# A change to a kernel

A Trainium2 kernel in Tile for eight cores. Each change is traced through the code before it is run; then its result is given, and at the end why.

## The reference

~~~python
import numpy as np
import jax
import jax.numpy as jnp
def _softmax(x, axis=-1):
    return jax.nn.softmax(x, axis=axis)
def _gelu(x):
    return jax.nn.gelu(x, approximate=True)
def _silu(x):
    return jax.nn.silu(x)
def _sigmoid(x):
    return jax.nn.sigmoid(x)
def _layernorm(x, axis=-1, eps=1e-05):
    m = jnp.mean(x, axis=axis, keepdims=True)
    v = jnp.var(x, axis=axis, keepdims=True)
    return (x - m) / jnp.sqrt(v + eps)
def _scatter_add(tgt, idx, src, axis=0):
    return tgt.at[idx].add(src)
def _segment_sum(src, seg, n):
    return jax.ops.segment_sum(src, seg, n)
kernel_name = 'mk_seq_postln_d1_jaxref_r4_e8eba2'
def setup_float32(seed: int=0):
    np.random.seed(seed)
    _w = jnp.asarray
    def _L0_attn_setup():
        import jax, jax.numpy as jnp
        import numpy as np
        B, N, D, BS = (2, 1024, 512, 64)
        def rms_norm(x):
            eps = jnp.asarray(jnp.finfo(x.dtype).eps, x.dtype)
            return x * jax.lax.rsqrt(jnp.mean(x * x, axis=-1, keepdims=True) + eps)
        def la_kernel(q, k, v, bs):
            b, n, d = q.shape
            T = n // bs
            qc = q.reshape(b, T, bs, d).transpose(1, 0, 2, 3)
            kc = k.reshape(b, T, bs, d).transpose(1, 0, 2, 3)
            vc = v.reshape(b, T, bs, d).transpose(1, 0, 2, 3)
            mask = jnp.tril(jnp.ones((bs, bs), q.dtype))
            def step(kv, qkv):
                qt, kt, vt = qkv
                s = jnp.einsum('bid,bjd->bij', qt, kt) * mask
                ot = jnp.einsum('bij,bjd->bid', s, vt) + jnp.einsum('bid,bde->bie', qt, kv)
                kv = kv + jnp.einsum('bjd,bje->bde', kt, vt)
                return (kv, ot)
            kv0 = jnp.zeros((b, d, d), q.dtype)
            _, o = jax.lax.scan(step, kv0, (qc, kc, vc))
            return o.transpose(1, 0, 2, 3).reshape(b, n, d)
        key = jax.random.key(0)
        ks = jax.random.split(key, 6)
        scale = 0.02
        x = jax.random.normal(ks[0], (B, N, D), jnp.float32)
        Wq = jax.random.normal(ks[1], (D, D), jnp.float32) * scale
        Wk = jax.random.normal(ks[2], (D, D), jnp.float32) * scale
        Wv = jax.random.normal(ks[3], (D, D), jnp.float32) * scale
        Wg = jax.random.normal(ks[4], (D, D), jnp.float32) * scale
        Wp = jax.random.normal(ks[5], (D, D), jnp.float32) * scale
        return {'x': x, 'Wq': Wq, 'Wk': Wk, 'Wv': Wv, 'Wg': Wg, 'Wp': Wp}
    _L0_attn_in = _L0_attn_setup()
    def _L0_ffn_setup():
        import jax, jax.numpy as jnp
        import numpy as np
        D_MODEL = 512
        D_EXPERT = 2048
        EPS = 1e-08
        def ternary_quant(w):
            scale = jnp.mean(jnp.abs(w)) + EPS
            q = jnp.clip(jnp.round(w / scale), -1.0, 1.0) * scale
            return w + jax.lax.stop_gradient(q - w)
        key = jax.random.key(0)
        k_x, k_up, k_gate, k_down = jax.random.split(key, 4)
        std_in = 1.0 / np.sqrt(D_MODEL)
        std_exp = 1.0 / np.sqrt(D_EXPERT)
        return {'x': jax.random.normal(k_x, (4, 512, D_MODEL), dtype=jnp.float32), 'W_up': jax.random.normal(k_up, (D_EXPERT, D_MODEL), dtype=jnp.float32) * std_in, 'W_gate': jax.random.normal(k_gate, (D_EXPERT, D_MODEL), dtype=jnp.float32) * std_in, 'W_down': jax.random.normal(k_down, (D_MODEL, D_EXPERT), dtype=jnp.float32) * std_exp}
    _L0_ffn_in = _L0_ffn_setup()
    _d = {'L0_attn_x': _L0_attn_in['x'], 'L0_attn_Wq': _L0_attn_in['Wq'], 'L0_attn_Wk': _L0_attn_in['Wk'], 'L0_attn_Wv': _L0_attn_in['Wv'], 'L0_attn_Wg': _L0_attn_in['Wg'], 'L0_attn_Wp': _L0_attn_in['Wp'], 'L0_ffn_W_up': _L0_ffn_in['W_up'], 'L0_ffn_W_gate': _L0_ffn_in['W_gate'], 'L0_ffn_W_down': _L0_ffn_in['W_down']}
    _x0 = _d['L0_attn_x']
    _d['L0_attn_x'] = jax.random.normal(jax.random.fold_in(jax.random.key(0), 1), (1, 4096, 512), dtype=_x0.dtype)
    del _x0
    return _d
def reference_float32(L0_attn_x, L0_attn_Wq, L0_attn_Wk, L0_attn_Wv, L0_attn_Wg, L0_attn_Wp, L0_ffn_W_up, L0_ffn_W_gate, L0_ffn_W_down):
    def _L0_attn_ref(x, Wq, Wk, Wv, Wg, Wp):
        import jax, jax.numpy as jnp
        import numpy as np
        B, N, D, BS = (2, 1024, 512, 64)
        def rms_norm(x):
            eps = jnp.asarray(jnp.finfo(x.dtype).eps, x.dtype)
            return x * jax.lax.rsqrt(jnp.mean(x * x, axis=-1, keepdims=True) + eps)
        def la_kernel(q, k, v, bs):
            b, n, d = q.shape
            T = n // bs
            qc = q.reshape(b, T, bs, d).transpose(1, 0, 2, 3)
            kc = k.reshape(b, T, bs, d).transpose(1, 0, 2, 3)
            vc = v.reshape(b, T, bs, d).transpose(1, 0, 2, 3)
            mask = jnp.tril(jnp.ones((bs, bs), q.dtype))
            def step(kv, qkv):
                qt, kt, vt = qkv
                s = jnp.einsum('bid,bjd->bij', qt, kt) * mask
                ot = jnp.einsum('bij,bjd->bid', s, vt) + jnp.einsum('bid,bde->bie', qt, kv)
                kv = kv + jnp.einsum('bjd,bje->bde', kt, vt)
                return (kv, ot)
            kv0 = jnp.zeros((b, d, d), q.dtype)
            _, o = jax.lax.scan(step, kv0, (qc, kc, vc))
            return o.transpose(1, 0, 2, 3).reshape(b, n, d)
        xn = rms_norm(x)
        q = jax.nn.silu(jnp.einsum('bnd,od->bno', xn, Wq))
        k = jax.nn.silu(jnp.einsum('bnd,od->bno', xn, Wk))
        v = jax.nn.silu(jnp.einsum('bnd,od->bno', xn, Wv))
        g = jax.nn.sigmoid(jnp.einsum('bnd,od->bno', xn, Wg))
        o = la_kernel(q, k, v, BS) * g
        return jnp.einsum('bnd,od->bno', o, Wp)
    def _L0_ffn_ref(x, W_up, W_gate, W_down):
        import jax, jax.numpy as jnp
        import numpy as np
        D_MODEL = 512
        D_EXPERT = 2048
        EPS = 1e-08
        def ternary_quant(w):
            scale = jnp.mean(jnp.abs(w)) + EPS
            q = jnp.clip(jnp.round(w / scale), -1.0, 1.0) * scale
            return w + jax.lax.stop_gradient(q - w)
        wu = ternary_quant(W_up)
        wg = ternary_quant(W_gate)
        wd = ternary_quant(W_down)
        up = jnp.einsum('bsd,ed->bse', x, wu)
        gate = jnp.einsum('bsd,ed->bse', x, wg)
        hidden = jax.nn.silu(up) * gate
        return jnp.einsum('bse,de->bsd', hidden, wd)
    x = L0_attn_x
    x = _layernorm(x + _L0_attn_ref(x, L0_attn_Wq, L0_attn_Wk, L0_attn_Wv, L0_attn_Wg, L0_attn_Wp), axis=-1)
    x = _layernorm(x + _L0_ffn_ref(x, L0_ffn_W_up, L0_ffn_W_gate, L0_ffn_W_down), axis=-1)
    return x
_drawn_inputs = setup_float32
def setup_float32(seed=0):
    import zlib
    import numpy as np
    out = dict(_drawn_inputs(seed))
    spreads = {}
    factors = {}
    for name, (base, spread) in spreads.items():
        noise = np.random.default_rng([zlib.crc32(name.encode()), seed]).standard_normal(out[name].shape)
        drawn = base * np.exp(spread * noise) if base else spread * noise
        out[name] = jnp.asarray(drawn.astype(out[name].dtype))
    for name, factor in factors.items():
        out[name] = (out[name] * factor).astype(out[name].dtype)
    return out
def setup_inputs():
    return {k: jnp.asarray(v).astype(jnp.bfloat16) for k, v in setup_float32(0).items()}
def reference(**inputs):
    out = reference_float32(**{k: v.astype(jnp.float32) for k, v in inputs.items()})
    return jax.tree.map(lambda v: v.astype(jnp.bfloat16), out)
~~~

## The kernel

This version passes the check below.

~~~python
from contextlib import ExitStack
import concourse.bass as bass
import concourse.tile as tile
from concourse import mybir
from concourse.libnrt import PhysicalAddress, get_dma_mask_from_physical, logical_to_physical_core_id
AF = mybir.ActivationFunctionType
ALU = mybir.AluOpType
AX = mybir.AxisListType
ET = mybir.EngineType
F32 = mybir.dt.float32
BF16 = mybir.dt.bfloat16
I32 = mybir.dt.int32
MESH = ("core_a", "core_b", "hbm")
GROUPS = [list(range(8))]
RMS_EPS = 1.1920928955078125e-07
LN_EPS = 1e-5
Q_EPS = 1e-8
MAGIC = float(0x5F3759DF)
def input_shard_spec():
    return {
        "L0_attn_x": (None, MESH, None),
        "L0_attn_Wg": (("core_a", "core_b"), "hbm"),
        "L0_attn_Wp": (("core_a", "core_b"), "hbm"),
        "L0_ffn_W_up": (MESH, None),
        "L0_ffn_W_gate": (MESH, None),
        "L0_ffn_W_down": (None, MESH),
    }
def kernel(tc, ins, outs):
    nc = tc.nc
    x_d = ins["L0_attn_x"]
    out_d = outs[0]
    P = 128
    H = 256
    with (
        tc.sbuf_pool(name="sb", bufs=1) as sb,
        tc.sbuf_pool(name="wk", bufs=2) as wk,
        tc.psum_pool(name="ptp", bufs=2) as ptp,
        tc.psum_pool(name="pmm", bufs=6) as pmm,
        tc.manual_schedule(engines={ET.PE, ET.Activation, ET.DVE, ET.SP, ET.Pool}),
        ExitStack() as stack,
    ):
        def S(shape, dt, name, tag=None):
            return sb.tile(shape, dt, name=name, tag=tag or name)
        def mm_tile():
            return pmm.tile([P, 512], F32, name="mm")
        def tp_tile():
            return ptp.tile([P, 1024], BF16, name="tp")
        xT = S([P, 4, 512], BF16, "xT")
        wT = {n: S([P, 4, 512], BF16, f"w{n}T") for n in "kvq"}
        gp_nat = S([P, 2, 256], BF16, "gp_nat")
        gp_loc = S([P, 2, 2, P], BF16, "gp_loc")
        ugT = S([P, 2, 4, 256], BF16, "ugT")
        dT = S([P, 2, 512], BF16, "dT")
        x_sb = S([P, 4, 512], BF16, "x_sb")
        xv = x_d[0].rearrange("(t p) d -> p t d", p=P)
        nc.sync.dma_start(out=x_sb[:, 0:2, :], in_=xv[:, 0:2, :])
        for c in (0, H):
            nc.sync.dma_start_transpose(out=wT["k"][:, :, c : c + H], in_=ins["L0_attn_Wk"][c : c + H, :])
        nc.sync.dma_start_transpose(out=xT[:, :, H:512], in_=x_d[0][H:512, :])
        nc.sync.dma_start_transpose(out=wT["v"][:], in_=ins["L0_attn_Wv"][:, :])
        nc.sync.dma_start(out=x_sb[:, 2:4, :], in_=xv[:, 2:4, :])
        nc.sync.dma_start_transpose(out=wT["q"][:], in_=ins["L0_attn_Wq"][:, :])
        nc.sync.dma_start_transpose(out=ugT[:, 0], in_=ins["L0_ffn_W_up"][:, :])
        nc.sync.dma_start_transpose(out=ugT[:, 1], in_=ins["L0_ffn_W_gate"][:, :])
        nc.sync.dma_start_transpose(out=dT[:], in_=ins["L0_ffn_W_down"][:, :])
        warm = S([P, 512], BF16, "warm")
        nc.vector.memset(warm[:], 0.0)
        tiny = S([P, 1], F32, "tiny")
        nc.vector.memset(tiny[:], 1.0)
        eps = S([P, 1], F32, "eps")
        nc.vector.memset(eps[:], LN_EPS)
        eps4 = S([P, 1], F32, "eps4")
        nc.vector.memset(eps4[:], 4.0 * LN_EPS)
        nc.scalar.activation(out=tiny[:], in_=tiny[:], func=AF.Silu)
        ident = S([P, P], BF16, "ident")
        nc.gpsimd.memset(ident[:], 1.0)
        nc.gpsimd.affine_select(out=ident[:], in_=ident[:], compare_op=ALU.is_equal, fill=0.0, base=0, pattern=[[1, P]], channel_multiplier=-1)
        ident2 = S([P, P], BF16, "ident2")
        nc.vector.tensor_scalar(out=ident2[:], in0=ident[:], scalar1=2.0, scalar2=None, op0=ALU.mult)
        ones = S([P, P], BF16, "ones")
        nc.vector.memset(ones[:], 1.0)
        c_red = S([P, 16], F32, "c_red")
        nc.vector.memset(c_red[:], 1.0 / (16.0 * 1048576.0))
        c_one = S([16, P], F32, "c_one")
        nc.vector.memset(c_one[:], 1.0)
        sc_loc = S([16, 4], F32, "sc_loc")
        nc.vector.memset(sc_loc[:], 0.0)
        cmask = S([P, 3 * P], BF16, "cmask")
        sc_all = S([16, 8, 4], F32, "sc_all")
        gp_all = [S([P, 8, 2, P], BF16, f"{n}_all") for n in "gp"]
        ug_loc = [S([P, 1024], BF16, f"ug_loc{i}") for i in range(2)]
        ug_all = [S([P, 8, 1024], BF16, f"ug_all{i}") for i in range(2)]
        dn_loc = S([P, 1024], BF16, "dn_loc")
        dn_all = S([P, 8, 1024], BF16, "dn_all")
        kv_loc = S([P, 2048], BF16, "kv_loc")
        kv_rcv = S([P, 2048], BF16, "kv_rcv")
        pf_loc = S([P, 2048], BF16, "pf_loc")
        pf_rcv = S([P, 2048], BF16, "pf_rcv")
        o_loc = [S([P, 512], BF16, f"o_loc{t}") for t in range(4)]
        o_rcv = [S([P, 7, 512], BF16, f"o_rcv{t}") for t in range(4)]
        nc.gpsimd.memset(cmask[:], 1.0)
        for b in (0, 2):
            nc.gpsimd.affine_select(out=cmask[:, b * P : (b + 1) * P], in_=cmask[:, b * P : (b + 1) * P], compare_op=ALU.is_ge, fill=0.0, base=0, pattern=[[1, P]], channel_multiplier=-1)
        nc.gpsimd.memset(pf_loc[:, 0:H], 0.0)
        def ln_mv(parts):
            mv = wk.tile([P, 2], F32, name="mv")
            st = wk.tile([P, len(parts), 6], F32, name="st", tag=f"st{len(parts)}")
            for j, z in enumerate(parts):
                nc.vector.bn_stats(out=st[:, j, :], in_=z)
            nc.vector.bn_aggr(out=mv[:], in_=st[:].rearrange("p a b -> p (a b)"))
            return mv
        def ln_rstd(mv, e):
            y = wk.tile([P, 1], F32, name="y")
            nc.scalar.activation(out=y[:], in_=mv[:, 1:2], func=AF.Abs_reciprocal_sqrt, bias=e[:])
            return y
        def ln_nmr(mv, y):
            nb = wk.tile([P, 1], F32, name="nb")
            nc.vector.scalar_tensor_tensor(out=nb[:], in0=mv[:, 0:1], scalar=-1.0, in1=y[:], op0=ALU.mult, op1=ALU.mult)
            return nb
        def ln_dve(out, z, mv, y):
            nc.vector.tensor_scalar(out=out, in0=z, scalar1=mv[:, 0:1], scalar2=y[:], op0=ALU.subtract, op1=ALU.mult)
        def ln_act(out, z, nb, y):
            nc.scalar.activation(out=out, in_=z, func=AF.Identity, scale=y[:], bias=nb[:])
        def tr4(dst_tile, srcs):
            for i, s in enumerate(srcs):
                nc.tensor.transpose(dst_tile[:, i * P : (i + 1) * P], s, ident[:])
        def evac(eng, out, in_):
            if eng == "a":
                nc.scalar.copy(out=out, in_=in_)
            else:
                nc.vector.tensor_copy(out=out, in_=in_)
        wps = mm_tile()
        def warm_up(n):
            for _ in range(n):
                nc.tensor.matmul(wps[:], lhsT=warm[:, 0:P], rhs=warm[:], start=True, stop=True)
        warm_up(5)
        ss = S([P, 4], F32, "ss")
        msq = S([P, 4], F32, "msq")
        rx = S([P, 4], F32, "rx")
        k_sb = S([P, 4, 512], BF16, "k_sb")
        v_sb = S([P, 4, 512], BF16, "v_sb")
        def x_sq(t):
            junk = wk.tile([P, 512], BF16, name="junk")
            nc.scalar.activation(out=junk[:], in_=x_sb[:, t, :], func=AF.Square, scale=512.0**-0.5, accum_out=ss[:, t : t + 1])
        def x_bn(t):
            st = wk.tile([P, 6], F32, name="st_x")
            mv = wk.tile([P, 2], F32, name="mv_x")
            nc.vector.bn_stats(out=st[:], in_=x_sb[:, t, :])
            nc.vector.bn_aggr(out=mv[:], in_=st[:])
            nc.vector.scalar_tensor_tensor(out=ss[:, t : t + 1], in0=mv[:, 0:1], scalar=mv[:, 0:1], in1=mv[:, 1:2], op0=ALU.mult, op1=ALU.add)
        def x_r(h):
            c = slice(2 * h, 2 * h + 2)
            w = wk.tile([P, 2], F32, name="rs_t")
            nc.vector.tensor_scalar(out=msq[:, c], in0=ss[:, c], scalar1=RMS_EPS, scalar2=None, op0=ALU.add)
            nc.vector.tensor_scalar(out=rx[:, c].bitcast(I32), in0=msq[:, c].bitcast(I32), scalar1=-0.5, scalar2=MAGIC, op0=ALU.mult, op1=ALU.add)
            for _ in range(2):
                nc.vector.tensor_tensor(out=w[:], in0=rx[:, c], in1=rx[:, c], op=ALU.mult)
                nc.vector.scalar_tensor_tensor(out=w[:], in0=w[:], scalar=-0.5, in1=msq[:, c], op0=ALU.mult, op1=ALU.mult)
                nc.vector.scalar_tensor_tensor(out=rx[:, c], in0=w[:], scalar=1.5, in1=rx[:, c], op0=ALU.add, op1=ALU.mult)
        def proj(nm, t):
            ps = mm_tile()
            for kd in range(4):
                nc.tensor.matmul(ps[:], lhsT=xT[:, kd, t * P : (t + 1) * P], rhs=wT[nm][:, kd, :], start=kd == 0, stop=kd == 3)
            return ps
        def silu(dst, t, ps):
            nc.scalar.activation(out=dst[:, t, :], in_=ps[:], func=AF.Silu, scale=rx[:, t : t + 1])
        def x_tr(t):
            tp = tp_tile()
            tr4(tp, [x_sb[:, t, kd * P : (kd + 1) * P] for kd in range(4)])
            nc.vector.tensor_copy(out=xT[:, :, t * P : (t + 1) * P], in_=tp[:, 0:512].rearrange("p (k n) -> p k n", k=4))
        x_sq(0)
        x_sq(1)
        x_tr(0)
        x_tr(1)
        kp = [mm_tile() for _ in range(4)]
        def k_proj(t, lo, hi):
            for kd in range(4):
                nc.tensor.matmul(kp[t][:, lo:hi], lhsT=xT[:, kd, t * P : (t + 1) * P], rhs=wT["k"][:, kd, lo:hi], start=kd == 0, stop=kd == 3)
        for c in (0, H):
            for t in (0, 1):
                k_proj(t, c, c + H)
        x_r(0)
        for t in (2, 3):
            k_proj(t, 0, 512)
        for t in (0, 1):
            silu(k_sb, t, kp[t])
        for i, n in enumerate("gp"):
            nc.scalar.dma_start(out=gp_nat[:, i, :], in_=ins[f"L0_attn_W{n}"][:, :])
        x_sq(2)
        x_bn(3)
        x_r(1)
        vp = [proj("v", 0), proj("v", 1)]
        for t in (0, 1):
            silu(v_sb, t, vp[t])
        for t in (2, 3):
            silu(k_sb, t, kp[t])
        kT = S([P, 4, 4, P], BF16, "kT", tag="wkT")
        nc.sync.dma_start_transpose(out=kT[:].rearrange("p t k n -> p (t k) n"), in_=k_sb[:].rearrange("p t d -> p (t d)"))
        dg = S([P, 512], BF16, "dg")
        rb = S([P, 512], BF16, "rb")
        xnT = S([P, 4, 512], BF16, "xnT")
        for t in range(4):
            nc.vector.tensor_scalar(out=dg[:, t * P : (t + 1) * P], in0=ident[:], scalar1=rx[:, t : t + 1], scalar2=None, op0=ALU.mult)
        vp += [proj("v", 2), proj("v", 3)]
        for t in (2, 3):
            silu(v_sb, t, vp[t])
        gtp = tp_tile()
        tr4(gtp, [gp_nat[:, i, k * P : (k + 1) * P] for i in range(2) for k in range(2)])
        rps = mm_tile()
        nc.tensor.matmul(rps[:], lhsT=ones[:], rhs=dg[:], start=True, stop=True)
        nc.vector.tensor_copy(out=rb[:], in_=rps[:])
        for kd in range(4):
            nc.vector.tensor_tensor(out=xnT[:, kd, :], in0=xT[:, kd, :], in1=rb[:], op=ALU.mult)
        kva = S([P, 2048], BF16, "kva")
        def kv_half(h):
            for kd in range(4):
                ps = mm_tile()
                for t in (2 * h, 2 * h + 1):
                    nc.tensor.matmul(ps[:], lhsT=k_sb[:, t, kd * P : (kd + 1) * P], rhs=v_sb[:, t, :], start=t == 2 * h, stop=t == 2 * h + 1)
                sl = slice(kd * 512, (kd + 1) * 512)
                if h == 0:
                    nc.scalar.copy(out=kva[:, sl], in_=ps[:])
                else:
                    nc.vector.tensor_tensor(out=kv_loc[:, sl], in0=ps[:], in1=kva[:, sl], op=ALU.add)
        ssw = S([P, 3], F32, "ssw")
        def abs_sum(i, w):
            nc.vector.tensor_reduce(out=ssw[:, i : i + 1], in_=w.rearrange("p a b -> p (a b)"), axis=AX.X, op=ALU.add, apply_absolute_value=True)
        nc.vector.tensor_copy(out=gp_loc[:].rearrange("p a k o -> p (a k o)"), in_=gtp[:, 0:512])
        cc = stack.enter_context(tc.collective(
            replica_groups=GROUPS,
            shared_outs=[sc_all[:], gp_all[0][:], gp_all[1][:], ug_all[0][:], ug_all[1][:], dn_all[:], kv_rcv[:], pf_rcv[:], *[o[:] for o in o_rcv]],
            sems=12,
        ))
        sem = list(cc.sems)
        def bcast(dst, src, s, **kw):
            inc = cc.remote_dma_broadcast_einops(dst, src, remote_sem=sem[s], **kw)
            cc.wait_inc(sem[s], inc, acquire=[dst])
        kv_half(0)
        kv_half(1)
        bcast(kv_rcv[:], kv_loc[:], 2, rearrange="R p (S f) -> S p (R f)", sizes={"S": 8})
        bcast(gp_all[0][:].rearrange("p r k o -> p r (k o)"), gp_loc[:, 0].rearrange("p k o -> p (k o)"), 0, repeat="R p f -> S p R f")
        for i, w in enumerate((ugT[:, 0], ugT[:, 1], dT[:])):
            abs_sum(i, w)
        def tern(eng, dst, src, i):
            pos = wk.tile([P, 4, P], BF16, name="pos", tag=f"pos{eng is nc.gpsimd}")
            neg = wk.tile([P, 4, P], BF16, name="neg", tag=f"neg{eng is nc.gpsimd}")
            eng.tensor_scalar(out=pos[:], in0=src, scalar1=thr[:, i : i + 1], scalar2=None, op0=ALU.is_gt)
            eng.tensor_scalar(out=neg[:], in0=src, scalar1=nthr[:, i : i + 1], scalar2=None, op0=ALU.is_lt)
            eng.tensor_tensor(out=dst, in0=pos[:], in1=neg[:], op=ALU.subtract)
        qT = S([P, 4, 512], BF16, "qT")
        tg = S([P, 4, 512], BF16, "tg")
        def proj_t(i, ot):
            ps = mm_tile()
            for kd in range(4):
                w = wT["q"][:, kd, ot * P : (ot + 1) * P] if i == 0 else gp_all[0][:, 2 * ot + kd // 2, kd % 2, :]
                nc.tensor.matmul(ps[:], lhsT=w, rhs=xnT[:, kd, :], start=kd == 0, stop=kd == 3)
            if i == 0:
                nc.scalar.activation(out=qT[:, ot, :], in_=ps[:], func=AF.Silu)
            else:
                nc.scalar.activation(out=tg[:, ot, :], in_=ps[:], func=AF.Tanh, scale=0.5)
        for ot in range(4):
            proj_t(0, ot)
        sps = [mm_tile(), mm_tile()]
        for kds in ((0, 1, 2), (3,)):
            for h in range(2):
                b = h * H
                for kd in kds:
                    nc.tensor.matmul(sps[h][:, 0:H], lhsT=kT[:, 2 * h, kd, :], rhs=qT[:, kd, b : b + H], start=kd == 0, stop=False)
                    nc.tensor.matmul(sps[h][:, H : H + P], lhsT=kT[:, 2 * h + 1, kd, :], rhs=qT[:, kd, b + P : b + H], start=False, stop=kd == 3)
        sh1 = S([P, 8, H], BF16, "sh1", tag="og0")
        sh2 = S([P, 8, H], BF16, "sh2", tag="wvT")
        kr = kv_rcv[:].rearrange("p (r f) -> p r f", r=8)
        pl = pf_loc[:].rearrange("p (r f) -> p r f", r=8)
        nc.vector.tensor_copy(out=sh1[:, 0], in_=kr[:, 0])
        nc.vector.tensor_tensor(out=sh1[:, 1:7], in0=kr[:, 1:7], in1=kr[:, 0:6], op=ALU.add)
        nc.vector.tensor_copy(out=pl[:, 1:3], in_=sh1[:, 0:2])
        scp = mm_tile()
        nc.tensor.matmul(scp[:16, 0:3], lhsT=c_red[:], rhs=ssw[:], start=True, stop=True)
        nc.vector.tensor_copy(out=sc_loc[:, 0:3], in_=scp[:16, 0:3])
        bcast(sc_all[:], sc_loc[:], 1, repeat="R p c -> S p R c")
        nc.vector.tensor_tensor(out=sh2[:, 2:7], in0=sh1[:, 2:7], in1=sh1[:, 0:5], op=ALU.add)
        nc.vector.tensor_copy(out=pl[:, 3:5], in_=sh2[:, 2:4])
        nc.vector.tensor_tensor(out=pl[:, 5:6], in0=sh2[:, 4:5], in1=kr[:, 0:1], op=ALU.add)
        nc.vector.tensor_tensor(out=pl[:, 6:7], in0=sh2[:, 5:6], in1=sh1[:, 1:2], op=ALU.add)
        nc.vector.tensor_tensor(out=pl[:, 7:8], in0=sh2[:, 6:7], in1=sh2[:, 2:3], op=ALU.add)
        bcast(pf_rcv[:], pf_loc[:], 3, rearrange="R p (S f) -> S p (R f)", sizes={"S": 8})
        bcast(gp_all[1][:].rearrange("p r k o -> p r (k o)"), gp_loc[:, 1].rearrange("p k o -> p (k o)"), 7, repeat="R p f -> S p R f")
        sT = []
        for h in range(2):
            s = S([P, 3 * P], BF16, f"sT{h}")
            nc.vector.tensor_tensor(out=s[:], in0=sps[h][:, 0 : 3 * P], in1=cmask[:], op=ALU.mult)
            sT.append(s)
        for ot in range(3):
            proj_t(1, ot)
        sbp = mm_tile()
        nc.tensor.matmul(sbp[:, 0:32], lhsT=c_one[:], rhs=sc_all[:].rearrange("p r c -> p (r c)"), start=True, stop=True)
        scl = S([P, 4], F32, "scl")
        thr = S([P, 4], F32, "thr")
        nthr = S([P, 4], F32, "nthr")
        sgd = S([P, 1], F32, "sgd")
        nc.vector.tensor_reduce(out=scl[:], in_=sbp[:, 0:32].rearrange("p (r c) -> p c r", c=4), axis=AX.X, op=ALU.add)
        nc.vector.tensor_scalar(out=scl[:], in0=scl[:], scalar1=Q_EPS, scalar2=None, op0=ALU.add)
        nc.vector.tensor_scalar(out=thr[:], in0=scl[:], scalar1=0.5, scalar2=None, op0=ALU.mult)
        nc.vector.tensor_scalar(out=nthr[:], in0=scl[:], scalar1=-0.5, scalar2=None, op0=ALU.mult)
        nc.vector.tensor_tensor(out=sgd[:], in0=scl[:, 1:2], in1=scl[:, 2:3], op=ALU.mult)
        def ug_tern(eng, et):
            for i in range(2):
                tern(eng, ug_loc[et][:, i * 512 : (i + 1) * 512].rearrange("p (k e) -> p k e", k=4), ugT[:, i, :, et * P : (et + 1) * P], i)
            bcast(ug_all[et][:], ug_loc[et][:], 4 + et, repeat="R p f -> S p R f")
        ug_tern(nc.vector, 0)
        ug_tern(nc.gpsimd, 1)
        proj_t(1, 3)
        nc.scalar.activation(out=tiny[:], in_=tiny[:], func=AF.Abs_reciprocal_sqrt)
        og = S([P, 4, 512], BF16, "og", tag="kv_loc")
        pf2 = S([P, 2048], BF16, "pf2")
        po = {}
        def pv(h, *prs):
            for pr in prs:
                ps = mm_tile()
                po[h, pr] = ps
                for e2 in range(2):
                    et = 2 * pr + e2
                    c = e2 * H
                    nc.tensor.matmul(ps[:, c : c + H], lhsT=v_sb[:, 2 * h, et * P : (et + 1) * P], rhs=sT[h][:, 0:H], start=e2 == 0, stop=False)
                    nc.tensor.matmul(ps[:, c + P : c + H], lhsT=v_sb[:, 2 * h + 1, et * P : (et + 1) * P], rhs=sT[h][:, H : H + P], start=False, stop=False)
        def inter(h, pr):
            st = (pf_rcv, pf2)[h]
            ps = po[h, pr]
            for e2 in range(2):
                et = 2 * pr + e2
                c = e2 * H
                for kd in range(4):
                    nc.tensor.matmul(ps[:, c : c + H], lhsT=st[:, kd * 512 + et * P : kd * 512 + (et + 1) * P], rhs=qT[:, kd, h * H : (h + 1) * H], start=False, stop=e2 == 1 and kd == 3)
        def gate(h, pr):
            nc.vector.scalar_tensor_tensor(
                out=og[:, 2 * pr : 2 * pr + 2, h * H : (h + 1) * H],
                in0=tg[:, 2 * pr : 2 * pr + 2, h * H : (h + 1) * H],
                scalar=1.0,
                in1=po[h, pr][:].rearrange("p (e n) -> p e n", e=2),
                op0=ALU.add,
                op1=ALU.mult,
            )
        x1 = S([P, 4, 512], BF16, "x1")
        x1T = S([P, 4, 512], BF16, "x1T")
        zp = [None] * 4
        def out_proj(t, *ets):
            if 0 in ets:
                zp[t] = mm_tile()
                if t == 1:
                    nc.tensor.matmul(zp[t][:], lhsT=ident2[:], rhs=x_sb[:, t, :], start=True, stop=False)
            for et in ets:
                nc.tensor.matmul(zp[t][:], lhsT=og[:, et, t * P : (t + 1) * P], rhs=gp_all[1][:, et // 2 :: 2, et % 2, :], start=t != 1 and et == 0, stop=et == 3)
        def resid(t):
            z = wk.tile([P, 512], F32, name="z")
            nc.vector.scalar_tensor_tensor(out=z[:], in0=x_sb[:, t, :], scalar=2.0, in1=zp[t][:], op0=ALU.mult, op1=ALU.add)
            return z
        def x1_tr(t, eng):
            tp = tp_tile()
            tr4(tp, [x1[:, t, kd * P : (kd + 1) * P] for kd in range(4)])
            evac(eng, x1T[:, :, t * P : (t + 1) * P], tp[:, 0:512].rearrange("p (k n) -> p k n", k=4))
        pv(0, 0, 1)
        for pr in range(2):
            inter(0, pr)
            gate(0, pr)
        nc.vector.tensor_tensor(out=pf2[:], in0=pf_rcv[:], in1=kva[:], op=ALU.add)
        pv(1, 0)
        out_proj(0, 0, 1, 2, 3)
        out_proj(1, 0, 1, 2, 3)
        z0 = resid(0)
        mv0 = ln_mv([z0[:]])
        y0 = ln_rstd(mv0, eps4)
        mv1 = ln_mv([zp[1][:]])
        nb0 = ln_nmr(mv0, y0)
        ln_act(x1[:, 0, :], z0[:], nb0, y0)
        y1 = ln_rstd(mv1, eps4)
        pv(1, 1)
        inter(1, 0)
        gate(1, 0)
        nb1 = ln_nmr(mv1, y1)
        ln_act(x1[:, 1, :], zp[1][:], nb1, y1)
        inter(1, 1)
        gate(1, 1)
        x1_tr(0, "a")
        out_proj(2, 0, 1)
        out_proj(3, 0, 1)
        x1_tr(1, "a")
        out_proj(2, 2, 3)
        out_proj(3, 2, 3)
        z2 = resid(2)
        z3 = resid(3)
        mv2 = ln_mv([z2[:]])
        y2 = ln_rstd(mv2, eps4)
        mv3 = ln_mv([z3[:]])
        y3 = ln_rstd(mv3, eps4)
        ln_dve(x1[:, 2, :], z2[:], mv2, y2)
        ln_dve(x1[:, 3, :], z3[:], mv3, y3)
        hT = [S([P, 4, 512], BF16, f"hT{i}", tag=n) for i, n in enumerate(("wkT", "wvT", "xT", "xnT"))]
        def up_gate(j, lo, hi):
            R, et = j % 8, j // 8
            n = hi - lo
            pu = mm_tile()
            if n <= H:
                pg, gu = pu[:, n : 2 * n], pu[:, 0:n]
            else:
                pg_ = mm_tile()
                pg, gu = pg_[:, 0:n], pu[:, 0:n]
            for i, ps in enumerate((gu, pg)):
                for kd in range(4):
                    off = (i * 4 + kd) * P
                    nc.tensor.matmul(ps, lhsT=ug_all[et][:, R, off : off + P], rhs=x1T[:, kd, lo:hi], start=kd == 0, stop=kd == 3)
            su = wk.tile([P, 512], BF16, name="su")
            nc.scalar.activation(out=su[:, 0:n], in_=gu, func=AF.Silu, scale=scl[:, 0:1])
            nc.vector.scalar_tensor_tensor(out=hT[j // 4][:, j % 4, lo:hi], in0=pg, scalar=sgd[:], in1=su[:, 0:n], op0=ALU.mult, op1=ALU.mult)
        NA = 8
        def a_blk(i, k, g):
            return hT[2 * (1 - k) + g][:, :, i * P : (i + 1) * P]
        def b_blk(k, n):
            c = (1 - k) * 512 + n * H
            return dn_all[:, :, c : c + H]
        A_SUM = [(7, (0, 1), (1, 1), ALU.subtract), (5, (0, 0), (0, 1), ALU.add), (1, (0, 0), (1, 1), ALU.add), (2, (1, 0), (1, 1), ALU.add), (6, (1, 0), (0, 0), ALU.subtract)]
        B_SUM = [(3, (0, 1), (1, 1), ALU.subtract), (4, (1, 0), (0, 0), ALU.subtract), (1, (0, 0), (1, 1), ALU.add), (7, (1, 0), (1, 1), ALU.add), (6, (0, 0), (0, 1), ALU.add)]
        sap = [S([P, 2, 8, P], BF16, f"sa{i}", tag=n) for i, n in enumerate(("k_sb", "x_sb", "pf_loc"))]
        sa = {r[0]: sap[i // 2][:, i % 2] for i, r in enumerate(A_SUM)}
        sbm = {r[0]: S([P, 8, H], BF16, f"sb{r[0]}", tag=n) for r, n in zip(B_SUM, ("qT", "tg", "v_sb", "kva", "pf2"))}
        def a_sum(i):
            m, p, q, op = A_SUM[i]
            for g in range(2):
                nc.vector.tensor_tensor(out=sa[m][:, 4 * g : 4 * g + 4], in0=a_blk(*p, g), in1=a_blk(*q, g), op=op)
        def b_sum(i):
            m, p, q, op = B_SUM[i]
            nc.vector.tensor_tensor(out=sbm[m][:], in0=b_blk(*p), in1=b_blk(*q), op=op)
        def st_a(m, k):
            if m in (3, 4):
                return a_blk(0 if m == 3 else 1, 0 if m == 3 else 1, k // 4)[:, k % 4, :]
            return sa[m][:, k]
        def st_b(m, k):
            if m in (2, 5):
                return b_blk(0 if m == 2 else 1, 0 if m == 2 else 1)[:, k, :]
            return sbm[m][:, k, :]
        for j in range(NA - 1):
            up_gate(j, 0, H)
        x1_tr(2, "d")
        x1_tr(3, "a")
        up_gate(NA - 1, 0, H)
        for et in range(2):
            tern(nc.vector, dn_loc[:, et * 512 : (et + 1) * 512].rearrange("p (k e) -> p k e", k=4), dT[:, et].rearrange("p (k e) -> p k e", k=4), 2)
        bcast(dn_all[:], dn_loc[:], 6, repeat="R p f -> S p R f")
        for j in range(NA, 16):
            up_gate(j, 0, 512)
            if 10 <= j < 15:
                b_sum(j - 10)
        for j in range(NA):
            up_gate(j, H, 512)
            if j < 5:
                a_sum(j)
        def down(ps, t, lo, hi, first):
            for n, j in enumerate(range(16)):
                R, et = j % 8, j // 8
                nc.tensor.matmul(ps, lhsT=hT[j // 4][:, j % 4, t * P : (t + 1) * P], rhs=dn_all[:, R, et * 512 + lo : et * 512 + hi], start=first and n == 0, stop=n == 15)
        nc.scalar.activation(out=tiny[:], in_=tiny[:], func=AF.Abs_reciprocal_sqrt)
        def strassen(m):
            ps = mm_tile()
            for k in range(8):
                nc.tensor.matmul(ps[:, 0:H], lhsT=st_a(m, k), rhs=st_b(m, k), start=k == 0, stop=k == 7)
            return ps[:, 0:H]
        ov = out_d[0].rearrange("(r t p) d -> t p r d", r=8, p=P)
        def send(t):
            s = sem[8 + t]
            for arm in tc.SwitchCoreId([ET.Pool, ET.SP], n=512):
                rank = arm.logical % 8
                phys = [logical_to_physical_core_id(arm.logical - rank + r, node_id_4=arm.node_id_4, trn_type="TRN2") for r in range(8)]
                masks = [get_dma_mask_from_physical(phys[r], phys[0]) for r in range(8)]
                if rank == 0:
                    nc.sync.dma_start(out=ov[t][:, 0, :], in_=o_loc[t][:])
                    cc.wait_inc(s, sum(m.bit_count() for m in masks[1:]), acquire=[o_rcv[t][:]])
                    nc.sync.dma_start(out=ov[t][:, 1:8, :], in_=o_rcv[t][:])
                else:
                    to = PhysicalAddress.from_phys(phys[0], node_id=arm.node_id_4)
                    cc.remote_dma(o_rcv[t][:, rank - 1, :], o_loc[t][:], remote_sem=s, pid=to.pnc, routing_id=to.rid, dma_engine_mask=masks[rank])
        za = wk.tile([P, 512], F32, name="z")
        zb = wk.tile([P, 512], F32, name="z")
        za1, za2, zb1, zb2 = za[:, 0:H], za[:, H:512], zb[:, 0:H], zb[:, H:512]
        def acc(out, a, b, op=ALU.add):
            nc.vector.tensor_tensor(out=out, in0=a, in1=b, op=op)
        def finish(t, z):
            mv = ln_mv([z])
            y = ln_rstd(mv, eps)
            ln_dve(o_loc[t][:], z, mv, y)
            send(t)
        m = strassen(3)
        acc(za2, x1[:, 0, H:512], m)
        acc(zb2, x1[:, 1, H:512], m)
        m = strassen(4)
        acc(za1, x1[:, 0, 0:H], m)
        acc(zb1, x1[:, 1, 0:H], m)
        m = strassen(5)
        acc(za1, za1, m, ALU.subtract)
        acc(za2, za2, m)
        m = strassen(1)
        acc(za1, za1, m)
        acc(zb2, zb2, m)
        m = strassen(7)
        acc(za1, za1, m)
        finish(0, za[:])
        m = strassen(2)
        acc(zb1, zb1, m)
        acc(zb2, zb2, m, ALU.subtract)
        m = strassen(6)
        acc(zb2, zb2, m)
        finish(1, zb[:])
        ps = mm_tile()
        down(ps[:], 2, 0, 512, True)
        z = wk.tile([P, 512], F32, name="z")
        acc(z[:], ps[:], x1[:, 2, :])
        finish(2, z[:])
        C = 384
        zc = wk.tile([P, C], F32, name="zc")
        ps = mm_tile()
        down(ps[:, 0:C], 3, 0, C, True)
        acc(zc[:], ps[:, 0:C], x1[:, 3, 0:C])
        ps = mm_tile()
        nc.tensor.matmul(ps[:, 0 : 512 - C], lhsT=ident[:], rhs=x1[:, 3, C:512], start=True, stop=False)
        down(ps[:, 0 : 512 - C], 3, C, 512, False)
        mv = ln_mv([zc[:], ps[:, 0 : 512 - C]])
        y = ln_rstd(mv, eps)
        nb = ln_nmr(mv, y)
        ln_act(o_loc[3][:, C:512], ps[:, 0 : 512 - C], nb, y)
        ln_dve(o_loc[3][:, 0:C], zc[:], mv, y)
        send(3)
~~~

## The check

Each version is built for the chip and then run in the instruction-level simulator with its race detector on. The run must end, and the outputs must be finite and agree with the reference within bounds. A version can fail by a data race, a semaphore race, a deadlock, NaN or inf, wrong values, a read of memory that it has not written, or a refusal by the build. The simulator fills memory that was never written with NaN and refuses most reads of bytes that still belong to an earlier tile. Tile gives a tile its slot at its first write; tiles of one tag take their slots in the order in which the code first writes them, while other ready work may be reordered; a deadlock over slots is found when the kernel is built.

## Change 1, to the kernel above

~~~diff
--- before.py
+++ after.py
@@ -48,7 +48,8 @@
         xT = S([P, 4, 512], BF16, "xT")
         wT = {n: S([P, 4, 512], BF16, f"w{n}T") for n in "kvq"}
         gp_nat = S([P, 2, 256], BF16, "gp_nat")
-        gp_loc = S([P, 2, 2, P], BF16, "gp_loc")
+        g_loc = S([P, 264], BF16, "g_loc")
+        p_loc = S([P, 256], BF16, "p_loc")
         ugT = S([P, 2, 4, 256], BF16, "ugT")
         dT = S([P, 2, 512], BF16, "dT")
         x_sb = S([P, 4, 512], BF16, "x_sb")
@@ -79,15 +80,11 @@
         nc.vector.tensor_scalar(out=ident2[:], in0=ident[:], scalar1=2.0, scalar2=None, op0=ALU.mult)
         ones = S([P, P], BF16, "ones")
         nc.vector.memset(ones[:], 1.0)
-        c_red = S([P, 16], F32, "c_red")
-        nc.vector.memset(c_red[:], 1.0 / (16.0 * 1048576.0))
-        c_one = S([16, P], F32, "c_one")
-        nc.vector.memset(c_one[:], 1.0)
-        sc_loc = S([16, 4], F32, "sc_loc")
-        nc.vector.memset(sc_loc[:], 0.0)
+        c_red = S([P, P], F32, "c_red")
+        nc.vector.memset(c_red[:], 1.0 / 1048576.0)
         cmask = S([P, 3 * P], BF16, "cmask")
-        sc_all = S([16, 8, 4], F32, "sc_all")
-        gp_all = [S([P, 8, 2, P], BF16, f"{n}_all") for n in "gp"]
+        g_all = S([P, 8, 264], BF16, "g_all")
+        p_all = S([P, 8, 2, P], BF16, "p_all")
         ug_loc = [S([P, 1024], BF16, f"ug_loc{i}") for i in range(2)]
         ug_all = [S([P, 8, 1024], BF16, f"ug_all{i}") for i in range(2)]
         dn_loc = S([P, 1024], BF16, "dn_loc")
@@ -166,8 +163,11 @@
             nc.scalar.activation(out=dst[:, t, :], in_=ps[:], func=AF.Silu, scale=rx[:, t : t + 1])
         def x_tr(t):
             tp = tp_tile()
-            tr4(tp, [x_sb[:, t, kd * P : (kd + 1) * P] for kd in range(4)])
-            nc.vector.tensor_copy(out=xT[:, :, t * P : (t + 1) * P], in_=tp[:, 0:512].rearrange("p (k n) -> p k n", k=4))
+            n = 2 if t == 0 else 4
+            for k in range(0, 4, n):
+                for i in range(k, k + n):
+                    nc.tensor.transpose(tp[:, i * P : (i + 1) * P], x_sb[:, t, i * P : (i + 1) * P], ident[:])
+                nc.vector.tensor_copy(out=xT[:, k : k + n, t * P : (t + 1) * P], in_=tp[:, k * P : (k + n) * P].rearrange("p (k n) -> p k n", k=n))
         x_sq(0)
         x_sq(1)
         x_tr(0)
@@ -222,14 +222,22 @@
                     nc.scalar.copy(out=kva[:, sl], in_=ps[:])
                 else:
                     nc.vector.tensor_tensor(out=kv_loc[:, sl], in0=ps[:], in1=kva[:, sl], op=ALU.add)
-        ssw = S([P, 3], F32, "ssw")
-        def abs_sum(i, w):
-            nc.vector.tensor_reduce(out=ssw[:, i : i + 1], in_=w.rearrange("p a b -> p (a b)"), axis=AX.X, op=ALU.add, apply_absolute_value=True)
-        nc.vector.tensor_copy(out=gp_loc[:].rearrange("p a k o -> p (a k o)"), in_=gtp[:, 0:512])
+        junk_w = S([P, 2, 1024], BF16, "junk_w", tag="pf2")
+        def abs_sum(i, w, on_act):
+            out = g_loc[:, 256 + 2 * i : 258 + 2 * i].bitcast(F32)
+            w = w.rearrange("p a b -> p (a b)")
+            if on_act:
+                nc.scalar.activation(out=junk_w[:, i - 1], in_=w, func=AF.Abs, accum_out=out)
+            else:
+                nc.vector.tensor_reduce(out=out, in_=w, axis=AX.X, op=ALU.add, apply_absolute_value=True)
+        nc.vector.memset(g_loc[:, 262:264], 0.0)
+        nc.vector.tensor_copy(out=g_loc[:, 0:256], in_=gtp[:, 0:256])
+        nc.vector.tensor_copy(out=p_loc[:], in_=gtp[:, 256:512])
+        abs_sum(0, ugT[:, 0], False)
         cc = stack.enter_context(tc.collective(
             replica_groups=GROUPS,
-            shared_outs=[sc_all[:], gp_all[0][:], gp_all[1][:], ug_all[0][:], ug_all[1][:], dn_all[:], kv_rcv[:], pf_rcv[:], *[o[:] for o in o_rcv]],
-            sems=12,
+            shared_outs=[g_all[:], p_all[:], ug_all[0][:], ug_all[1][:], dn_all[:], kv_rcv[:], pf_rcv[:], *[o[:] for o in o_rcv]],
+            sems=10,
         ))
         sem = list(cc.sems)
         def bcast(dst, src, s, **kw):
@@ -237,10 +245,11 @@
             cc.wait_inc(sem[s], inc, acquire=[dst])
         kv_half(0)
         kv_half(1)
-        bcast(kv_rcv[:], kv_loc[:], 2, rearrange="R p (S f) -> S p (R f)", sizes={"S": 8})
-        bcast(gp_all[0][:].rearrange("p r k o -> p r (k o)"), gp_loc[:, 0].rearrange("p k o -> p (k o)"), 0, repeat="R p f -> S p R f")
-        for i, w in enumerate((ugT[:, 0], ugT[:, 1], dT[:])):
-            abs_sum(i, w)
+        abs_sum(1, ugT[:, 1], True)
+        abs_sum(2, dT[:], True)
+        bcast(kv_rcv[:], kv_loc[:], 1, rearrange="R p (S f) -> S p (R f)", sizes={"S": 8})
+        bcast(g_all[:], g_loc[:], 0, repeat="R p f -> S p R f")
+        p_inc = cc.remote_dma_broadcast_einops(p_all[:].rearrange("p r k o -> p r (k o)"), p_loc[:], remote_sem=sem[2], repeat="R p f -> S p R f")
         def tern(eng, dst, src, i):
             pos = wk.tile([P, 4, P], BF16, name="pos", tag=f"pos{eng is nc.gpsimd}")
             neg = wk.tile([P, 4, P], BF16, name="neg", tag=f"neg{eng is nc.gpsimd}")
@@ -252,7 +261,7 @@
         def proj_t(i, ot):
             ps = mm_tile()
             for kd in range(4):
-                w = wT["q"][:, kd, ot * P : (ot + 1) * P] if i == 0 else gp_all[0][:, 2 * ot + kd // 2, kd % 2, :]
+                w = wT["q"][:, kd, ot * P : (ot + 1) * P] if i == 0 else g_all[:, 2 * ot + kd // 2, (kd % 2) * P : (kd % 2 + 1) * P]
                 nc.tensor.matmul(ps[:], lhsT=w, rhs=xnT[:, kd, :], start=kd == 0, stop=kd == 3)
             if i == 0:
                 nc.scalar.activation(out=qT[:, ot, :], in_=ps[:], func=AF.Silu)
@@ -274,39 +283,36 @@
         nc.vector.tensor_copy(out=sh1[:, 0], in_=kr[:, 0])
         nc.vector.tensor_tensor(out=sh1[:, 1:7], in0=kr[:, 1:7], in1=kr[:, 0:6], op=ALU.add)
         nc.vector.tensor_copy(out=pl[:, 1:3], in_=sh1[:, 0:2])
-        scp = mm_tile()
-        nc.tensor.matmul(scp[:16, 0:3], lhsT=c_red[:], rhs=ssw[:], start=True, stop=True)
-        nc.vector.tensor_copy(out=sc_loc[:, 0:3], in_=scp[:16, 0:3])
-        bcast(sc_all[:], sc_loc[:], 1, repeat="R p c -> S p R c")
         nc.vector.tensor_tensor(out=sh2[:, 2:7], in0=sh1[:, 2:7], in1=sh1[:, 0:5], op=ALU.add)
         nc.vector.tensor_copy(out=pl[:, 3:5], in_=sh2[:, 2:4])
         nc.vector.tensor_tensor(out=pl[:, 5:6], in0=sh2[:, 4:5], in1=kr[:, 0:1], op=ALU.add)
         nc.vector.tensor_tensor(out=pl[:, 6:7], in0=sh2[:, 5:6], in1=sh1[:, 1:2], op=ALU.add)
         nc.vector.tensor_tensor(out=pl[:, 7:8], in0=sh2[:, 6:7], in1=sh2[:, 2:3], op=ALU.add)
-        bcast(pf_rcv[:], pf_loc[:], 3, rearrange="R p (S f) -> S p (R f)", sizes={"S": 8})
-        bcast(gp_all[1][:].rearrange("p r k o -> p r (k o)"), gp_loc[:, 1].rearrange("p k o -> p (k o)"), 7, repeat="R p f -> S p R f")
+        pf_inc = cc.remote_dma_broadcast_einops(pf_rcv[:], pf_loc[:], remote_sem=sem[2], rearrange="R p (S f) -> S p (R f)", sizes={"S": 8})
+        cc.wait_inc(sem[2], p_inc + pf_inc, acquire=[pf_rcv[:], p_all[:]])
         sT = []
         for h in range(2):
             s = S([P, 3 * P], BF16, f"sT{h}")
             nc.vector.tensor_tensor(out=s[:], in0=sps[h][:, 0 : 3 * P], in1=cmask[:], op=ALU.mult)
             sT.append(s)
+        ssw = S([P, 3], F32, "ssw")
+        nc.vector.tensor_reduce(out=ssw[:], in_=g_all[:, :, 256:262].bitcast(F32).rearrange("p r c -> p c r"), axis=AX.X, op=ALU.add)
         for ot in range(3):
             proj_t(1, ot)
         sbp = mm_tile()
-        nc.tensor.matmul(sbp[:, 0:32], lhsT=c_one[:], rhs=sc_all[:].rearrange("p r c -> p (r c)"), start=True, stop=True)
-        scl = S([P, 4], F32, "scl")
-        thr = S([P, 4], F32, "thr")
-        nthr = S([P, 4], F32, "nthr")
+        nc.tensor.matmul(sbp[:, 0:3], lhsT=c_red[:], rhs=ssw[:], start=True, stop=True)
+        scl = S([P, 3], F32, "scl")
+        thr = S([P, 3], F32, "thr")
+        nthr = S([P, 3], F32, "nthr")
         sgd = S([P, 1], F32, "sgd")
-        nc.vector.tensor_reduce(out=scl[:], in_=sbp[:, 0:32].rearrange("p (r c) -> p c r", c=4), axis=AX.X, op=ALU.add)
-        nc.vector.tensor_scalar(out=scl[:], in0=scl[:], scalar1=Q_EPS, scalar2=None, op0=ALU.add)
+        nc.vector.tensor_scalar(out=scl[:], in0=sbp[:, 0:3], scalar1=Q_EPS, scalar2=None, op0=ALU.add)
         nc.vector.tensor_scalar(out=thr[:], in0=scl[:], scalar1=0.5, scalar2=None, op0=ALU.mult)
         nc.vector.tensor_scalar(out=nthr[:], in0=scl[:], scalar1=-0.5, scalar2=None, op0=ALU.mult)
         nc.vector.tensor_tensor(out=sgd[:], in0=scl[:, 1:2], in1=scl[:, 2:3], op=ALU.mult)
         def ug_tern(eng, et):
             for i in range(2):
                 tern(eng, ug_loc[et][:, i * 512 : (i + 1) * 512].rearrange("p (k e) -> p k e", k=4), ugT[:, i, :, et * P : (et + 1) * P], i)
-            bcast(ug_all[et][:], ug_loc[et][:], 4 + et, repeat="R p f -> S p R f")
+            bcast(ug_all[et][:], ug_loc[et][:], 3 + et, repeat="R p f -> S p R f")
         ug_tern(nc.vector, 0)
         ug_tern(nc.gpsimd, 1)
         proj_t(1, 3)
@@ -349,7 +355,7 @@
                 if t == 1:
                     nc.tensor.matmul(zp[t][:], lhsT=ident2[:], rhs=x_sb[:, t, :], start=True, stop=False)
             for et in ets:
-                nc.tensor.matmul(zp[t][:], lhsT=og[:, et, t * P : (t + 1) * P], rhs=gp_all[1][:, et // 2 :: 2, et % 2, :], start=t != 1 and et == 0, stop=et == 3)
+                nc.tensor.matmul(zp[t][:], lhsT=og[:, et, t * P : (t + 1) * P], rhs=p_all[:, et // 2 :: 2, et % 2, :], start=t != 1 and et == 0, stop=et == 3)
         def resid(t):
             z = wk.tile([P, 512], F32, name="z")
             nc.vector.scalar_tensor_tensor(out=z[:], in0=x_sb[:, t, :], scalar=2.0, in1=zp[t][:], op0=ALU.mult, op1=ALU.add)
@@ -363,7 +369,7 @@
             inter(0, pr)
             gate(0, pr)
         nc.vector.tensor_tensor(out=pf2[:], in0=pf_rcv[:], in1=kva[:], op=ALU.add)
-        pv(1, 0)
+        pv(1, 0, 1)
         out_proj(0, 0, 1, 2, 3)
         out_proj(1, 0, 1, 2, 3)
         z0 = resid(0)
@@ -373,7 +379,6 @@
         nb0 = ln_nmr(mv0, y0)
         ln_act(x1[:, 0, :], z0[:], nb0, y0)
         y1 = ln_rstd(mv1, eps4)
-        pv(1, 1)
         inter(1, 0)
         gate(1, 0)
         nb1 = ln_nmr(mv1, y1)
@@ -444,7 +449,7 @@
         up_gate(NA - 1, 0, H)
         for et in range(2):
             tern(nc.vector, dn_loc[:, et * 512 : (et + 1) * 512].rearrange("p (k e) -> p k e", k=4), dT[:, et].rearrange("p (k e) -> p k e", k=4), 2)
-        bcast(dn_all[:], dn_loc[:], 6, repeat="R p f -> S p R f")
+        bcast(dn_all[:], dn_loc[:], 5, repeat="R p f -> S p R f")
         for j in range(NA, 16):
             up_gate(j, 0, 512)
             if 10 <= j < 15:
@@ -465,7 +470,7 @@
             return ps[:, 0:H]
         ov = out_d[0].rearrange("(r t p) d -> t p r d", r=8, p=P)
         def send(t):
-            s = sem[8 + t]
+            s = sem[6 + t]
             for arm in tc.SwitchCoreId([ET.Pool, ET.SP], n=512):
                 rank = arm.logical % 8
                 phys = [logical_to_physical_core_id(arm.logical - rank + r, node_id_4=arm.node_id_4, trn_type="TRN2") for r in range(8)]
~~~

### Trace

**Step 1. Hunks.**
- `gp_loc` is split into `g_loc` [P,264] and `p_loc` [P,256].
- `c_red` becomes [P,P] with 1/1048576. `c_one`, `sc_loc` and `sc_all` go. `gp_all` becomes `g_all` [P,8,264] and `p_all` [P,8,2,P].
- `x_tr(0)` copies its PSUM tile in two halves.
- `abs_sum` writes fp32 views inside `g_loc`. Two of the three sums move to ACT, with `junk_w` under tag `pf2`. `sems` falls from 12 to 10.
- The kv broadcast takes sem 1, g takes sem 0, and p takes sem 2 with no wait of its own.
- `proj_t` indexes `g_all`.
- The `scp` tile and the `sc_all` broadcast go. pf also uses sem 2, with one wait for `p_inc + pf_inc`. `ssw` is now a reduce over `g_all`, and `sbp` has 3 columns.
- ug takes sems 3 and 4, dn takes sem 5, send takes sems 6 to 9. `out_proj` reads `p_all`.
- `pv(1, 1)` moves ahead of `out_proj(0, ...)`.

**Step 2. Does the split `x_tr(0)` race in a PSUM bank?** For t=0, n=2. Transposes 0 and 1 fill `tp[:, 0:256]`, DVE copies that, then transposes 2 and 3 fill 256:512 of the same 2 KiB bank, followed by a second copy. The Trainium skill's PSUM page says a TensorE write and a VectorE read collide on one bank and quadrant even at disjoint columns. Nothing in the printed lines waits explicitly, but Tile's bank tracker orders any same-bank pair of two engines within one tensor, so transpose 2 follows the first copy. The later transposes clear written bits, not data. Source and destination halves both use k:k+2, giving [P,2,128] on each side. For t=1, n=4 and the old form remains.

**Step 3. Are all bytes of `g_loc` written before its broadcast?** Columns 0:256 come from `gtp[:, 0:256]`, 256:258 from `abs_sum(0)`, 258:260 and 260:262 from the two ACT sums, and 262:264 from the memset. That covers all 264 columns, all traced before `bcast(g_all[:], g_loc[:], 0, ...)`. The fp32 views start at bytes 512, 516 and 520, multiples of 4. Row r of `g_all` starts at byte 528r, also a multiple of 4, so `g_all[:, :, 256:262].bitcast(F32)` is [P,8,3] with a row step of 132 words. Alignment holds.

**Step 4. ACT sums.** `w` is [P,1024] for `ugT[:, 1]` (4×256) and for `dT` (2×512). `junk_w[:, i - 1]` is index 0 and then 1, each [P,1024]. `accum_out` is an fp32 [P,1], as in `x_sq`, which also accumulates into memory not cleared beforehand. Abs is listed among the functions present in every table set. The operands are legal.

**Step 5. Tag `pf2`.** The order of first writes is `junk_w` (ACT, in `abs_sum(1)`), then `pf2` (DVE add), then `sbm[6]`. All are 4096 bytes. `junk_w`'s last access is `abs_sum(2)`, which needs only `dT`, loaded near the start. Nothing before that release depends on `pf2`, so there is no slot cycle.

**Step 6. Semaphore 2 serves two broadcasts: can one set of increments satisfy a wait meant for the other?** There is one wait, `cc.wait_inc(sem[2], p_inc + pf_inc, acquire=[pf_rcv[:], p_all[:]])`. Some peer's pf increments may land before another's p increments, but every increment ever aimed at sem 2 is in that sum. The wait therefore passes only when both transfers from every sender have landed. No earlier wait takes a partial value, and no later increment uses sem 2. The DMA page's hazard concerns a partial threshold on a shared semaphore, which is absent here. `p_all` is first read in `out_proj` and `pf_rcv` in `inter`, both after the acquire. Indices: g 0, kv 1, p and pf 2, ug 3 and 4, dn 5, send 6+t up to 9. Ten semaphores suffice without overlap.

**Step 7. Cross-engine cycles.** Sends are traced as kv, g, p, pf. The g send needs the ACT sums, which need the SP transposes of `ugT` and `dT`. Those are queued before the `kT` transpose, so they wait on nothing computed. The g data do not depend on any peer. pf depends on `pl`, which needs `kv_rcv`, whose wait comes earlier. Each core runs the same sequence, so no core waits for a send that sits behind its own wait. DVE's new `ssw` reduce follows the `pl` writes and `sT`, so it cannot hold pf back.

**Step 8. PSUM slots after removing `scp` and moving `pv(1, 1)`.** The mm tiles in order are sps0, sps1, p10, p11, p12, sbp, p13, po00, po01, po10, po11, zp0, zp1, zp2, zp3. With six slots, sps1 is freed by the `sT` multiply, p10, p11, p12 and p13 each by a Tanh, sbp by the `scl` line, its only reader, and po00 and po01 by `gate(0, *)`, before zp2 and zp3. The live peak is po10, po11, zp0, zp1, zp2, zp3, exactly six. The next allocation, in `up_gate`, takes zp0's slot after `resid(0)`, which waits on no `up_gate`. `po[1,1]` stays open across the out projections, but they lie in other banks, so its written bits survive until `inter(1, 1)`.

**Step 9. Values.** `ssw` sums the 8 ranks per partition. The `c_red` matmul sums 128 partitions and divides by 1048576 = 2048·512, broadcast over all 128 outputs. The old form summed 16 identical rows of 1/16, which is the same mean. `scl`, `thr` and `nthr` have 3 columns, and indices 0 to 2 are used. In `proj_t`, `(kd % 2) * P` matches the k-major order of `gtp[:, 0:256]`. `p_loc` takes 256:512, the i=1 blocks. The fp32 matmul output has 3 columns in one bank.

**Step 10. Could the packed fp32 sums look like NaN?** `g_loc` is declared BF16, and the low half of an fp32 word can have an all-ones exponent field, roughly 1 in 256. Over 3072 words on eight cores, some such patterns are likely. They pass only through the broadcast, source and destination both BF16, hence a byte copy without a cast. Arithmetic reads use the F32 view, and `proj_t` reads only 0:256. Whether a finiteness check looks at DMA data is not printed; it remains an unseen risk.

**Step 11. Space.** Changes per partition: `c_red` +448 B, `gp_all` +128, `gp_loc` about +16, `c_one` −512, `sc_all` −128, `sc_loc` −16. The total shrinks.

**Step 12. Weighing.** No race, starvation or wrong index was found. The riskiest new access is the read of `p_all` under a semaphore shared with pf, closed by the single wait for `p_inc + pf_inc`. The residual doubt is the fp32 words carried in a bf16 broadcast and the width-changing bitcast. The forecast is a pass.

Verdict before the run: it passes the check (chance of passing: 80 in 100).

### Result

The version produced NaN or inf.

~~~text
concourse.bass_interp.WorkerFailure: Worker process crashed during simulation: 2 (exit code 1), 4 (exit code 1), 5 (exit code 1), 7 (exit code 1)
Worker 2 raised bass_rust.NonfiniteError: g_loc_113 has 2 nan elements, 0.005918560606060606%
(The other workers' errors are in this exception's `raised`, and on stderr.)
~~~

## Trying a fix

Step 10 named this risk. In `g_loc_113`, 2 of 128 × 264 = 33792 bf16 elements are 0.0059186%, which fits the whole-tile source of the g broadcast; likely both are low halves of `abs_sum`'s fp32 words. The packed tile needs fp32 type through the broadcast, as `sc_loc` had.

~~~diff
--- before.py
+++ after.py
@@ -49,5 +49,5 @@
         wT = {n: S([P, 4, 512], BF16, f"w{n}T") for n in "kvq"}
         gp_nat = S([P, 2, 256], BF16, "gp_nat")
-        g_loc = S([P, 264], BF16, "g_loc")
+        g_loc = S([P, 132], F32, "g_loc")
         p_loc = S([P, 256], BF16, "p_loc")
         ugT = S([P, 2, 4, 256], BF16, "ugT")
@@ -84,5 +84,5 @@
         nc.vector.memset(c_red[:], 1.0 / 1048576.0)
         cmask = S([P, 3 * P], BF16, "cmask")
-        g_all = S([P, 8, 264], BF16, "g_all")
+        g_all = S([P, 8, 132], F32, "g_all")
         p_all = S([P, 8, 2, P], BF16, "p_all")
         ug_loc = [S([P, 1024], BF16, f"ug_loc{i}") for i in range(2)]
@@ -225,5 +225,5 @@
         junk_w = S([P, 2, 1024], BF16, "junk_w", tag="pf2")
         def abs_sum(i, w, on_act):
-            out = g_loc[:, 256 + 2 * i : 258 + 2 * i].bitcast(F32)
+            out = g_loc[:, P + i : P + i + 1]
             w = w.rearrange("p a b -> p (a b)")
             if on_act:
@@ -231,6 +231,6 @@
             else:
                 nc.vector.tensor_reduce(out=out, in_=w, axis=AX.X, op=ALU.add, apply_absolute_value=True)
-        nc.vector.memset(g_loc[:, 262:264], 0.0)
-        nc.vector.tensor_copy(out=g_loc[:, 0:256], in_=gtp[:, 0:256])
+        nc.vector.memset(g_loc[:, 131:132], 0.0)
+        nc.vector.tensor_copy(out=g_loc[:, 0:P].bitcast(BF16), in_=gtp[:, 0:256])
         nc.vector.tensor_copy(out=p_loc[:], in_=gtp[:, 256:512])
         abs_sum(0, ugT[:, 0], False)
@@ -262,5 +262,5 @@
             ps = mm_tile()
             for kd in range(4):
-                w = wT["q"][:, kd, ot * P : (ot + 1) * P] if i == 0 else g_all[:, 2 * ot + kd // 2, (kd % 2) * P : (kd % 2 + 1) * P]
+                w = wT["q"][:, kd, ot * P : (ot + 1) * P] if i == 0 else g_all[:, 2 * ot + kd // 2, (kd % 2) * 64 : (kd % 2 + 1) * 64].bitcast(BF16)
                 nc.tensor.matmul(ps[:], lhsT=w, rhs=xnT[:, kd, :], start=kd == 0, stop=kd == 3)
             if i == 0:
@@ -297,5 +297,5 @@
             sT.append(s)
         ssw = S([P, 3], F32, "ssw")
-        nc.vector.tensor_reduce(out=ssw[:], in_=g_all[:, :, 256:262].bitcast(F32).rearrange("p r c -> p c r"), axis=AX.X, op=ALU.add)
+        nc.vector.tensor_reduce(out=ssw[:], in_=g_all[:, :, P : P + 3].rearrange("p r c -> p c r"), axis=AX.X, op=ALU.add)
         for ot in range(3):
             proj_t(1, ot)
~~~

The sums now travel as the fp32 numbers they are. Each pair of finite bf16 weights also forms a finite fp32 word, since its upper half holds the exponent. Rows stay 528 bytes, and the broadcast form matches the old fp32 `sc_all` one. The new risk is the narrowing bitcast, on the copy's output and the matmul's weights; a race hidden behind the NaN is possible but none was found. A pass is likely. Chance of passing: 85 in 100.

The patched version passed the check.

The run confirms that nothing in the patched version fails the check, with both narrowing bitcasts in use; it was not run on a chip. The patch only quiets the check: `g_loc` and `g_all` hold and move the same bytes as before, under F32. It adds no order and keeps the packing. It gives up the finiteness test of lower-half weights in the broadcast; `proj_t` still reads them as BF16. No other broadcast shown mixes types.

## Why change 1 failed

The simulator tested the bytes of `g_loc` as bf16 numbers, the type both of the tile and of its use in `bcast(g_all[:], g_loc[:], 0, ...)`, and the lower halves of the fp32 sums can be NaN patterns in that type. The runs do not show whether the tile's declared type or the access's type decides. The original kernel was protected by F32 `sc_loc` and `sc_all`.

On a chip only the checker objects: source and destination are both BF16, so the DMA casts nothing, and the sums are read back through the F32 view.

The trace in hindsight. Step 10 found the place and then let it go. It counted 3072 words, about 1 in 256, and wrote that "some such patterns are likely", which is about 12 over eight cores if the bits are uniform. It then reasoned as a chip would: a byte copy, with arithmetic only through the F32 view. It left open whether a finiteness check looks at data moved by DMA, called that "an unseen risk", and step 12 kept it only as a residual doubt under a forecast of a pass.

The check as printed fails a version for NaN or inf, and the broadcast reads the packed words as BF16 before any F32 read. A likely pattern meeting that check deserved to lead the weighing.

Step 3 closed on alignment and on all 264 columns being written, without asking what the written bits mean in bf16. Step 12 then ranked the `p_all` semaphore as riskiest, although step 6 had closed it correctly. The space and semaphore counts hold on recount. Step 8 does name the wrong set for the live peak: the first matmul into `zp2` reads the part of `og` that `gate(1, 0)` writes, and `gate(1, 0)` is the last reader of po10, so po10 and zp2 are never live together. That slip is harmless.

The patched version keeps the packed broadcast and changes only the type that it carries, so the fault lay in the type, as step 10 had suspected.

To carry over. When a change packs fp32 words into a bf16 tile through `bitcast`, check every access that uses the tile's own type: lower halves can be NaN patterns to the simulator even though the bytes are only moved.
